# Five-engine fp32 graph-network kernel with hand-placed semaphores: fused column pass with on-chip transposes, then four paired row sweeps with projections and layer norms

A Trainium2 kernel in raw Bass, reviewed for correctness before it was run.

## The reference

~~~python
import numpy as np
import jax
import jax.numpy as jnp
def _softmax(x, axis=-1):
    return jax.nn.softmax(x, axis=axis)
def _gelu(x):
    return jax.nn.gelu(x, approximate=True)
def _silu(x):
    return jax.nn.silu(x)
def _sigmoid(x):
    return jax.nn.sigmoid(x)
def _layernorm(x, axis=-1, eps=1e-05):
    m = jnp.mean(x, axis=axis, keepdims=True)
    v = jnp.var(x, axis=axis, keepdims=True)
    return (x - m) / jnp.sqrt(v + eps)
def _scatter_add(tgt, idx, src, axis=0):
    return tgt.at[idx].add(src)
def _segment_sum(src, seg, n):
    return jax.ops.segment_sum(src, seg, n)
kernel_name = 'mk_adj_resnorm_d2_adj_r2_2e3fe5'
def setup_inputs(seed: int=0):
    np.random.seed(seed)
    _w = jnp.asarray
    def _rec_inputs():
        import jax
        import jax.numpy as jnp
        _gk = jax.random.key(seed)
        x = 0.0001732 + 1 * jax.random.normal(jax.random.fold_in(_gk, 1), (5120, 64), jnp.float32)
        _w = (1.0 + jnp.arange(5120, dtype=jnp.float32)) ** (-0.5)
        _w = _w / _w.mean()
        _pij = jnp.clip(0.003125 * _w[:, None] * _w[None, :], 0.0, 1.0)
        _a = jax.random.uniform(jax.random.fold_in(_gk, 2), (5120, 5120)) < _pij
        _af = _a.astype(jnp.float32)
        _af = _af * jax.random.uniform(jax.random.fold_in(_gk, 3), (5120, 5120), jnp.float32, 0.05, 0.02)
        adj = _af
        return (x, adj)
    x, adj = _rec_inputs()
    def _L0_gnn_setup():
        import jax, jax.numpy as jnp
        import numpy as np
        N_USERS = 2048
        N_ITEMS = 3072
        EMB = 64
        LN_EPS = 1e-05
        key = jax.random.key(seed)
        ks = jax.random.split(key, 10)
        N = N_USERS + N_ITEMS
        ego = jax.random.normal(ks[0], (N, EMB), jnp.float32)
        adj = (jax.random.uniform(ks[1], (N, N), jnp.float32) < 0.01).astype(jnp.float32) * 0.02
        xav = float(np.sqrt(6.0 / (EMB + EMB)))
        W_u = jax.random.uniform(ks[2], (EMB, EMB), jnp.float32, -xav, xav)
        W_i = jax.random.uniform(ks[3], (EMB, EMB), jnp.float32, -xav, xav)
        diag_u = jax.random.uniform(ks[4], (N_USERS,), jnp.float32, 0.99, 1.01)
        diag_i = jax.random.uniform(ks[5], (N_ITEMS,), jnp.float32, 0.99, 1.01)
        par_u = jax.random.uniform(ks[6], (2,), jnp.float32, 0.0, 0.99)
        par_i = jax.random.uniform(ks[7], (2,), jnp.float32, 0.0, 0.99)
        ln_gamma = jnp.ones((EMB,), jnp.float32)
        ln_beta = jnp.zeros((EMB,), jnp.float32)
        return {'ego_embeddings': ego, 'adj': adj, 'W_u': W_u, 'diag_u': diag_u, 'par_u': par_u, 'W_i': W_i, 'diag_i': diag_i, 'par_i': par_i, 'ln_gamma': ln_gamma, 'ln_beta': ln_beta}
    _L0_gnn_all = _L0_gnn_setup()
    _L0_gnn_in = {k: v for k, v in _L0_gnn_all.items() if k in ('W_u', 'diag_u', 'par_u', 'W_i', 'diag_i', 'par_i', 'ln_gamma', 'ln_beta')}
    del _L0_gnn_all
    def _L1_gnn_setup():
        import jax, jax.numpy as jnp
        import numpy as np
        N, F_IN, F_OUT, K = (8192, 64, 64, 3)
        key = jax.random.key(seed)
        k1, k2, k3, k4 = jax.random.split(key, 4)
        x = jax.random.normal(k1, (N, F_IN), dtype=jnp.float32)
        L_tilde = jax.random.normal(k2, (N, N), dtype=jnp.float32) / np.float32(np.sqrt(N))
        stdv = 1.0 / np.sqrt(F_OUT)
        weights = jax.random.uniform(k3, (K + 1, F_IN, F_OUT), dtype=jnp.float32, minval=-stdv, maxval=stdv)
        bias = jax.random.uniform(k4, (F_OUT,), dtype=jnp.float32, minval=-stdv, maxval=stdv)
        return {'x': x, 'L_tilde': L_tilde, 'weights': weights, 'bias': bias}
    _L1_gnn_all = _L1_gnn_setup()
    _L1_gnn_in = {k: v for k, v in _L1_gnn_all.items() if k in ('weights', 'bias')}
    del _L1_gnn_all
    return {'x': x, 'adj': adj, 'L0_gnn_W_u': _L0_gnn_in['W_u'], 'L0_gnn_diag_u': _L0_gnn_in['diag_u'], 'L0_gnn_par_u': _L0_gnn_in['par_u'], 'L0_gnn_W_i': _L0_gnn_in['W_i'], 'L0_gnn_diag_i': _L0_gnn_in['diag_i'], 'L0_gnn_par_i': _L0_gnn_in['par_i'], 'L0_gnn_ln_gamma': _L0_gnn_in['ln_gamma'], 'L0_gnn_ln_beta': _L0_gnn_in['ln_beta'], 'L1_gnn_weights': _L1_gnn_in['weights'], 'L1_gnn_bias': _L1_gnn_in['bias']}
def reference(x, adj, L0_gnn_W_u, L0_gnn_diag_u, L0_gnn_par_u, L0_gnn_W_i, L0_gnn_diag_i, L0_gnn_par_i, L0_gnn_ln_gamma, L0_gnn_ln_beta, L1_gnn_weights, L1_gnn_bias):
    import jax
    import jax.numpy as jnp
    def _L0_gnn_ref(ego_embeddings, adj, W_u, diag_u, par_u, W_i, diag_i, par_i, ln_gamma, ln_beta):
        import jax, jax.numpy as jnp
        import numpy as np
        N_USERS = 2048
        N_ITEMS = 3072
        EMB = 64
        LN_EPS = 1e-05
        nu = diag_u.shape[0]
        res = ego_embeddings
        ego_u = ego_embeddings[:nu]
        ego_i = ego_embeddings[nu:]
        u = par_u[0] * par_u[1] * (diag_u[:, None] * ego_u @ W_u) + ego_u
        i = par_i[0] * par_i[1] * (diag_i[:, None] * ego_i @ W_i) + ego_i
        e = jnp.concatenate([u, i], axis=0)
        h = adj @ (adj.T @ e)
        mu = jnp.mean(h, axis=-1, keepdims=True)
        var = jnp.var(h, axis=-1, keepdims=True)
        out = (h - mu) * jax.lax.rsqrt(var + LN_EPS) * ln_gamma + ln_beta + res
        return out
    def _L1_gnn_ref(x, L_tilde, weights, bias):
        import jax, jax.numpy as jnp
        import numpy as np
        N, F_IN, F_OUT, K = (8192, 64, 64, 3)
        T_prev = x
        out = T_prev @ weights[0]
        T_curr = L_tilde @ x
        out = out + T_curr @ weights[1]
        for k in range(2, K + 1):
            T_next = 2.0 * (L_tilde @ T_curr) - T_prev
            out = out + T_next @ weights[k]
            T_prev, T_curr = (T_curr, T_next)
        return out + bias
    x = _layernorm(x + _L0_gnn_ref(x, adj, L0_gnn_W_u, L0_gnn_diag_u, L0_gnn_par_u, L0_gnn_W_i, L0_gnn_diag_i, L0_gnn_par_i, L0_gnn_ln_gamma, L0_gnn_ln_beta), axis=-1)
    x = _layernorm(x + _L1_gnn_ref(x, adj, L1_gnn_weights, L1_gnn_bias), axis=-1)
    return x
_drawn_inputs = setup_inputs
def setup_inputs(seed=0):
    import zlib
    import numpy as np
    out = dict(_drawn_inputs(seed))
    spreads = {'L0_gnn_ln_gamma': (1.0, 0.2), 'L0_gnn_ln_beta': (0.0, 0.1)}
    factors = {'L0_gnn_diag_u': 8.0, 'L0_gnn_W_i': 6.07, 'L0_gnn_diag_i': 8.0}
    for name, (base, spread) in spreads.items():
        noise = np.random.default_rng([zlib.crc32(name.encode()), seed]).standard_normal(out[name].shape)
        drawn = base * np.exp(spread * noise) if base else spread * noise
        out[name] = jnp.asarray(drawn.astype(out[name].dtype))
    for name, factor in factors.items():
        out[name] = (out[name] * factor).astype(out[name].dtype)
    return out
~~~

## The kernel

A first version; none has passed the check yet.

The kernel computes both residual GNN layers in one launch while streaming the 5120x5120 adjacency as few times as possible. Four of the ten column blocks are transposed on the TensorEngine as they arrive, so their share of `adj @ p` needs no second load, and the last one stays in `kept`. Four row sweeps in alternating direction then multiply each streamed block by two operands at once wherever the next sweep's operand is already known, parking partial sums in `save`. Projections, layer norms and stores are threaded between row units, with every dependency carried by explicit semaphores.

~~~python
import numpy as np
import concourse.bass as bass
import concourse.mybir as mybir
from concourse.alu_op_type import AluOpType as ALU
F32 = mybir.dt.float32
ACT = mybir.ActivationFunctionType
N, D = 5120, 64
USERS = 2048
P = 128
BLK = 512
SUB = BLK // P
NB = N // BLK
TILES = N // P
FUSED = 4
PLAIN = NB - FUSED
RING = NB
EPS = 1e-5
LO, HI = slice(0, D), slice(D, 2 * D)
def unit_of(s, i):
    return NB * s + (i if s % 2 == 0 else NB - 1 - i)
def row_of(u):
    return u // NB, (u % NB if (u // NB) % 2 == 0 else NB - 1 - u % NB)
UNITS = 4 * NB
def row_blocks(s, i):
    if s == 0 and i < PLAIN:
        return ([("single", j, LO, -1) for j in range(i, PLAIN)]
                + [("pair", j, None, unit_of(0, j)) for j in range(i)])
    if s == 0:
        return ([("pair", j, None, unit_of(0, j)) for j in range(PLAIN)]
                + [("single", j, HI, unit_of(0, j)) for j in range(PLAIN, i)])
    if s == 1:
        return ([("single", i, HI, unit_of(0, i))]
                + [("pair", j, None, unit_of(1, j)) for j in range(NB - 1, i, -1)])
    if s == 2:
        return ([("single", i, LO, unit_of(1, i))]
                + [("pair", j, None, unit_of(2, j)) for j in range(i)])
    return [("single", j, HI, unit_of(2, j)) for j in range(NB - 1, i - 1, -1)]
def has(kind, u):
    return any(b[0] == kind for b in row_blocks(*row_of(u)))
def stays(j):
    return j == NB - 1
def dve_sums(u):
    return row_of(u) != (3, 0)
def act_sums(u):
    s, i = row_of(u)
    return {0: i >= PLAIN, 1: i < PLAIN + 1, 2: True, 3: True}[s]
def act_saves(u):
    return row_of(u)[0] < 3 and has("pair", u)
def dve_saves(u):
    s, i = row_of(u)
    return s == 0 and i > PLAIN
def upto(flag, u):
    return sum(flag(v) for v in range(u + 1))
def projection(u):
    s, i = row_of(u)
    return {1: 0, 3: NB}[s] + u % NB
TURN = 2 * NB
COLS = NB
ALL_H = FUSED * NB
EACH = SUB // 2
class Steps:
    def __init__(self, eng, sem):
        self.eng, self.sem, self.base, self.n = eng, sem, 0, 0
    def link(self, ins):
        self.n += 1
        ins.then_inc(self.sem, 1)
        self.eng.wait_ge(self.sem, self.base + self.n)
def projections_in(u):
    if u == 2 * NB:
        return [u - 2, u - 1]
    if u == UNITS:
        return [u - 2, u - 1]
    return [u - 2] if NB <= u - 2 < 2 * NB - 2 or 3 * NB <= u - 2 else []
def build(nc, a_nat, a_tr, x, xT, w_u, w_i, diag, par_u, par_i, gamma, beta, bias, weights, out):
    from contextlib import ExitStack
    ctx = ExitStack()
    with ctx:
        def sb(name, shape):
            return ctx.enter_context(nc.sbuf_tensor(name, shape, F32))
        def sem(name):
            return ctx.enter_context(nc.semaphore(name))
        ring = sb("ring", [P, RING, SUB, BLK])
        kept = sb("kept", [P, NB, SUB, BLK])
        ops = sb("ops", [P, TILES, 2 * D])
        acc = sb("acc", [P, TILES, D])
        save = sb("save", [P, NB, BLK])
        sums = sb("sums", [P, 2, BLK])
        tmp = sb("tmp", [P, SUB, D])
        work = sb("work", [P, SUB, D])
        result = sb("result", [P, SUB, D])
        pfused = sb("pfused", [P, SUB, D])
        feat = sb("feat", [P, BLK])
        ident = sb("ident", [P, P])
        w10_sb, w32_sb = sb("w10_sb", [P, D]), sb("w32_sb", [P, D])
        wu_sb, wi_sb = sb("wu_sb", [D, D]), sb("wi_sb", [D, D])
        gamma_sb, beta_sb, bias_sb = sb("gamma_sb", [P, D]), sb("beta_sb", [P, D]), sb("bias_sb", [P, D])
        diag_sb, par_sb, coef = sb("diag_sb", [P, TILES]), sb("par_sb", [P, 4]), sb("coef", [P, 2])
        stats, mv = sb("stats", [P, SUB, 6]), sb("mv", [P, SUB, 2])
        veps, rstd, minus_half = sb("veps", [P, SUB]), sb("rstd", [P, SUB]), sb("minus_half", [P, SUB])
        xT_sb = save[0:D].rearrange("p b c -> p (b c)")
        bank = [ctx.enter_context(nc.psum_tensor(f"bank{n}", [P, BLK], F32)) for n in range(8)]
        PAIR_BANK, TURN_BANK, PROJ_BANK = 4, 6, 7
        loaded = [sem(f"loaded{n}") for n in range(RING)]
        inputs_in = sem("inputs_in")
        const_step = sem("const_step")
        xw_done = sem("xw_done")
        e_ready = sem("e_ready")
        plain_used = sem("plain_used")
        fused_done = sem("fused_done")
        turned_a, turned_d = sem("turned_a"), sem("turned_d")
        kept_a, kept_d = sem("kept_a"), sem("kept_d")
        col_out = sem("col_out")
        col_turned = sem("col_turned")
        col_ready = sem("col_ready")
        h_done = sem("h_done")
        h_saved = sem("h_saved")
        blocks_used = sem("blocks_used")
        row_done = sem("row_done")
        sum_a, sum_d = sem("sum_a"), sem("sum_d")
        saved_a, saved_d = sem("saved_a"), sem("saved_d")
        row_turned = sem("row_turned")
        row_ready = sem("row_ready")
        pair_turned = sem("pair_turned")
        feat_ready = sem("feat_ready")
        proj_done = sem("proj_done")
        proj_used = sem("proj_used")
        var_ready, rstd_ready = sem("var_ready"), sem("rstd_ready")
        dve_step = sem("dve_step")
        result_ready = sem("result_ready")
        stored = sem("stored")
        block = ctx.enter_context(nc.Block())
        INPUTS = 15
        NORMS = 3 * NB
        def slot_of(b, fused):
            return (2 * b + (not fused)) % RING
        @block.sync
        def _(sp):
            def load(slot, src):
                sp.dma_start(ring[:, slot], src).then_inc(loaded[slot], 16)
            def wait_used(q, b, fused):
                if fused:
                    sp.wait_ge(turned_d, EACH * (NB * q + b + 1))
                else:
                    sp.wait_ge(plain_used, NB * q + b + 1)
            back = RING // 2
            def turn(q, first):
                for b in range(NB):
                    for fused in (True, False):
                        if b >= back:
                            wait_used(q, b - back, fused)
                        elif not first:
                            wait_used(q - 1, b + NB - back, fused)
                        col = q + PLAIN if fused else q
                        load(slot_of(b, fused), a_nat[bass.ds(col * NB + b, 1)].rearrange("o p c -> p (o c)")
                             .rearrange("p (a c) -> p a c", a=SUB))
            turn(0, True)
            with sp.Fori(1, FUSED) as q:
                turn(q, False)
            for c in range(FUSED, PLAIN):
                for b in range(NB):
                    if c == FUSED:
                        wait_used(FUSED - 1, NB - back + b // 2, b % 2 == 0)
                    else:
                        wait_used(c - 1, b, False)
                    load(b, a_nat[c * NB + b].rearrange("p (a c) -> p a c", a=SUB))
            gone = []
            for u in range(UNITS):
                s, i = row_of(u)
                row = row_blocks(s, i)
                for m, (kind, j, half, need) in enumerate(row):
                    if stays(j):
                        continue
                    n = len(gone)
                    if n < RING:
                        wait_used(PLAIN - 1, n, False)
                    else:
                        sp.wait_ge(*gone[n - RING])
                    load(n % RING, a_tr[i * NB + j].rearrange("p (a c) -> p a c", a=SUB))
                    done = sum(g[0] is blocks_used for g in gone)
                    gone.append((row_done, u + 1) if m == len(row) - 1 else (blocks_used, done + 1))
        @block.tensor
        def _(pe):
            def single(into, lhs, rhs, first=True, last=True):
                for a in range(SUB):
                    ins = nc.tensor.matmul(bank[into][LO if a % 2 == 0 else HI, :], lhs(a), rhs(a),
                                           start=first and a < 2, stop=last and a >= 2)
                return ins
            def transposes(into, src):
                for a in range(SUB):
                    ins = nc.tensor.transpose(bank[into][:, a * P:(a + 1) * P], src(a), ident[:, :])
                return ins
            pe.wait_ge(inputs_in, 16 * INPUTS)
            for g in range(TILES // 8):
                w = wu_sb if g * 8 * P < USERS else wi_sb
                for t in range(8):
                    tile = g * 8 + t
                    ins = nc.tensor.matmul(bank[g][:, t * D:(t + 1) * D],
                                           xT_sb[:, tile * P:(tile + 1) * P], w[:, :], start=True, stop=True)
                ins.then_inc(xw_done, 1)
            pe.wait_ge(e_ready, TILES // 8)
            pe.wait_ge(const_step, 3)
            def column_block(b, slot, at, into):
                pe.wait_ge(loaded[slot], at)
                return single(into, lambda a: ops[:, SUB * b + a, HI], lambda a: ring[:, slot, a, :],
                              b == 0, b == NB - 1)
            def turn_column(k, which):
                pe.wait_ge(col_out, k + 1)
                transposes(2 + which, lambda a: sums[:, which, a * P:(a + 1) * P]).then_inc(col_turned, 1)
            def add_h(q, b, first):
                if b == 0:
                    pe.wait_ge(col_ready, 2 * q + 1)
                pe.wait_ge(kept_a, EACH * (NB * q + b + 1))
                pe.wait_ge(kept_d, EACH * (NB * q + b + 1))
                if not (first and b < 2):
                    pe.wait_ge(h_saved, NB * q + b - 1)
                single(PAIR_BANK + b % 2, lambda a: pfused[:, a, :],
                       lambda a: kept[:, b, a, :]).then_inc(h_done, 1)
            def turn_block(q, b, slices, first):
                for k in slices:
                    if not (first and b == 0 and k < 2):
                        pe.wait_ge(kept_d if k % 2 else kept_a, EACH * (NB * q + b) + k // 2)
                    transposes(TURN_BANK + k % 2, lambda a: ring[:, slot_of(b, True), a, k * P:(k + 1) * P]
                               ).then_inc(turned_d if k % 2 else turned_a, 1)
            def turn(q, nth):
                first = nth == 0
                for b in range(NB):
                    at = 16 * (2 * q + 2 * b // RING + 1)
                    if b == 0 and not first:
                        pe.wait_ge(col_out, 2 * q)
                    ins = column_block(b, slot_of(b, True), at, 0)
                    if b == NB - 1:
                        ins.then_inc(fused_done, 1)
                    if b and not first:
                        add_h(q - 1, b - 1, nth == 1)
                    if b:
                        turn_block(q, b - 1, (0, 1), first)
                    column_block(b, slot_of(b, False), at, 1).then_inc(plain_used, 1)
                    if b == 0 and not first:
                        turn_column(2 * q - 2, 0)
                        turn_column(2 * q - 1, 1)
                    if b:
                        turn_block(q, b - 1, (2, 3), first)
                if not first:
                    add_h(q - 1, NB - 1, nth == 1)
                turn_block(q, NB - 1, range(SUB), first)
            turn(0, 0)
            turn(1, 1)
            with pe.Fori(2, FUSED) as q:
                turn(q, 2)
            for c in range(FUSED, PLAIN):
                k = FUSED + c
                pe.wait_ge(col_out, k - 1)
                for b in range(NB):
                    at = 16 * (2 * FUSED + c - FUSED + 1)
                    column_block(b, b, at, k % 2).then_inc(plain_used, 1)
                    if b == 0 and c == FUSED:
                        turn_column(k - 2, 0)
                    if b == 0:
                        turn_column(k - 1, (k - 1) % 2)
                    if b and c == FUSED:
                        add_h(FUSED - 1, b - 1, False)
                if c == FUSED:
                    add_h(FUSED - 1, NB - 1, False)
            state = {"n": 0, "ready": 0}
            def need_row(u):
                if u + 1 > state["ready"]:
                    pe.wait_ge(row_ready, u + 1)
                    state["ready"] = u + 1
            def turn_last(u):
                if u == 0:
                    return turn_column(COLS - 1, 1)
                v = u - 1
                pe.wait_ge(sum_d, upto(dve_sums, v))
                pe.wait_ge(sum_a, upto(act_sums, v)) if upto(act_sums, v) else None
                pe.wait_ge(saved_a, upto(act_saves, v)) if upto(act_saves, v) else None
                transposes(v % 4, lambda a: sums[:, v % 2, a * P:(a + 1) * P]).then_inc(row_turned, 1)
            def project_turn(v):
                w, i = projection(v), row_of(v)[1]
                need_row(v)
                if w:
                    pe.wait_ge(feat_ready, w)
                else:
                    pe.wait_ge(kept_a, EACH * ALL_H)
                transposes(TURN_BANK, lambda a: ops[:, SUB * i + a, :]).then_inc(pair_turned, 1)
            def project(v):
                w = projection(v)
                weights = w10_sb if w < NB else w32_sb
                pe.wait_ge(feat_ready, w + 1)
                if w:
                    pe.wait_ge(proj_used, w)
                else:
                    pe.wait_ge(kept_d, EACH * ALL_H)
                for a in range(SUB):
                    ins = nc.tensor.matmul(bank[PROJ_BANK][:, a * D:(a + 1) * D], feat[:, a * P:(a + 1) * P],
                                           weights[:, :], start=True, stop=True)
                ins.then_inc(proj_done, 1)
            for u in range(UNITS):
                s, i = row_of(u)
                row = row_blocks(s, i)
                if u >= 4:
                    need_row(u - 4)
                elif u < 2:
                    pe.wait_ge(col_out, COLS - 1 + u)
                else:
                    pe.wait_ge(col_ready, COLS - 3 + u)
                singles = [m for m, b in enumerate(row) if b[0] == "single"]
                pairs = [m for m, b in enumerate(row) if b[0] == "pair"]
                if pairs:
                    before = [v for v in range(u) if v % 2 == u % 2 and has("pair", v)]
                    if before:
                        v = before[-1]
                        pe.wait_ge(sum_d, upto(dve_sums, v))
                        pe.wait_ge(saved_a, upto(act_saves, v))
                        if upto(dve_saves, v):
                            pe.wait_ge(saved_d, upto(dve_saves, v))
                    else:
                        pe.wait_ge(h_saved, ALL_H)
                turned, project_at = False, None
                for m, (kind, j, half, need) in enumerate(row):
                    if not turned and (m == 1 or need == u - 1):
                        turn_last(u)
                        turned = True
                        todo = projections_in(u)
                        for v in todo[:-1]:
                            project_turn(v)
                            project(v)
                        if todo:
                            project_turn(todo[-1])
                            project_at = m
                    if need >= 0:
                        need_row(need)
                    if s == 0 and kind == "single" and half == LO:
                        pe.wait_ge(col_ready, COLS if j == PLAIN - 1 else COLS - 1)
                    if stays(j):
                        block_of = lambda a: kept[:, i, a, :]
                    else:
                        slot, times = state["n"] % RING, state["n"] // RING
                        pe.wait_ge(loaded[slot], 16 * (NB + times + 1))
                        block_of = lambda a: ring[:, slot, a, :]
                        state["n"] += 1
                    if kind == "single":
                        ins = single(u % 4, lambda a: ops[:, SUB * j + a, half], block_of,
                                     m == singles[0], m == singles[-1])
                    else:
                        for a in range(SUB):
                            ins = nc.tensor.matmul(bank[PAIR_BANK + u % 2][:, :], ops[:, SUB * j + a, :],
                                                   block_of(a), start=m == pairs[0] and a == 0,
                                                   stop=m == pairs[-1] and a == SUB - 1)
                    if m == len(row) - 1:
                        ins.then_inc(row_done, 1)
                    elif not stays(j):
                        ins.then_inc(blocks_used, 1)
                    if project_at == m:
                        project(projections_in(u)[-1])
                        project_at = None
            turn_last(UNITS)
            for v in projections_in(UNITS):
                project_turn(v)
                project(v)
        @block.scalar
        def _(act):
            def bc(v):
                return v.partition_broadcast(P)
            for to, src in ((xT_sb, xT), (wu_sb[:, :], w_u), (wi_sb[:, :], w_i), (acc[:, :, :], x),
                            (diag_sb[:, 0:USERS // P], diag[0]), (diag_sb[:, USERS // P:], diag[1]),
                            (par_sb[:, 0:2], bc(par_u)), (par_sb[:, 2:4], bc(par_i)),
                            (gamma_sb[:, :], bc(gamma)), (beta_sb[:, :], bc(beta)), (bias_sb[:, :], bc(bias)),
                            (w10_sb[LO, :], weights[1]), (w10_sb[HI, :], weights[0]),
                            (w32_sb[LO, :], weights[3]), (w32_sb[HI, :], weights[2])):
                act.dma_start(to, src).then_inc(inputs_in, 16)
            def copy(to, src):
                return nc.scalar.activation(to, src, ACT.Copy)
            def column_out(k, which, done, at):
                act.wait_ge(done, at)
                if not (isinstance(k, int) and k < 2):
                    act.wait_ge(col_turned, k - 1)
                copy(sums[:, which, :], bank[which][:, :]).then_inc(col_out, 1)
            def keep(q, b, k):
                act.wait_ge(turned_a, EACH * (NB * q + b) + k // 2 + 1)
                copy(kept[:, b, k, :], bank[TURN_BANK][:, :]).then_inc(kept_a, 1)
            def turn(q):
                for b in range(NB - 1):
                    if b == NB - 2:
                        column_out(2 * q, 0, fused_done, q + 1)
                    keep(q, b, 0)
                    if b == NB - 2:
                        column_out(2 * q + 1, 1, plain_used, NB * (q + 1))
                    keep(q, b, 2)
                keep(q, NB - 1, 0)
                keep(q, NB - 1, 2)
            act.wait_ge(e_ready, TILES // 8)
            turn(0)
            with act.Fori(1, FUSED) as q:
                turn(q)
            for c in range(FUSED, PLAIN):
                column_out(FUSED + c, (FUSED + c) % 2, plain_used, NB * (c + 1))
            def feats(u):
                for v in projections_in(u):
                    w = projection(v)
                    act.wait_ge(pair_turned, w + 1)
                    if w:
                        act.wait_ge(proj_done, w)
                    copy(feat[:, :], bank[TURN_BANK][:, :]).then_inc(feat_ready, 1)
            def store(v):
                i = row_of(v)[1]
                act.wait_ge(result_ready, projection(v) - NB + 1)
                act.dma_start(out[:, SUB * i:SUB * (i + 1), :], result[:, :, :]).then_inc(stored, 16)
            for u in range(UNITS):
                s, i = row_of(u)
                feats(u)
                if u >= 3 * NB + 3:
                    store(u - 3)
                act.wait_ge(row_done, u + 1)
                if u < 2:
                    act.wait_ge(col_turned, COLS - 1 + u)
                else:
                    act.wait_ge(row_turned, u - 1)
                single_bank, pair_bank = bank[u % 4], bank[PAIR_BANK + u % 2]
                into = sums[:, u % 2, :]
                if act_sums(u):
                    if s == 0:
                        act.wait_ge(h_saved, ALL_H)
                        ins = copy(into[HI], save[HI, i, :])
                    elif s == 1:
                        ins = copy(into[LO], single_bank[LO, :])
                    elif s == 2:
                        ins = copy(into[HI], single_bank[HI, :])
                    elif i:
                        ins = copy(into[LO], single_bank[LO, :])
                    else:
                        ins = copy(into, single_bank[:, :])
                    ins.then_inc(sum_a, 1)
                if act_saves(u):
                    act.wait_ge(sum_d, upto(dve_sums, u))
                    if upto(act_sums, u):
                        act.wait_ge(sum_a, upto(act_sums, u))
                    if dve_saves(u):
                        ins = copy(save[:, i, :], single_bank[:, :])
                    elif s == 1:
                        ins = copy(save[LO, i, :], pair_bank[LO, :])
                    else:
                        ins = copy(save[HI, i, :], pair_bank[HI, :])
                    ins.then_inc(saved_a, 1)
            store(UNITS - 3)
            feats(UNITS)
            store(UNITS - 2)
            store(UNITS - 1)
            act.wait_ge(stored, 16 * NB)
        @block.vector
        def _(dve):
            steps = Steps(dve, dve_step)
            link = steps.link
            add = lambda to, a, b: nc.vector.tensor_tensor(to, a, b, ALU.add)
            mul = lambda to, a, b: nc.vector.tensor_tensor(to, a, b, ALU.mult)
            dve.wait_ge(inputs_in, 16 * INPUTS)
            mul(coef[:, 0:1], par_sb[:, 0:1], par_sb[:, 1:2])
            link(mul(coef[:, 1:2], par_sb[:, 2:3], par_sb[:, 3:4]))
            for n, part in enumerate((diag_sb[:, 0:USERS // P], diag_sb[:, USERS // P:])):
                ins = nc.vector.tensor_scalar(part, part, coef[:, n:n + 1], None, ALU.mult)
            link(ins)
            for g in range(TILES // 8):
                part = slice(8 * g, 8 * g + 8)
                scaled = sums[:, g % 2, :].rearrange("p (t d) -> p t d", d=D)
                dve.wait_ge(xw_done, g + 1)
                link(mul(scaled, bank[g][:, :].rearrange("p (t d) -> p t d", d=D),
                         diag_sb[:, part].unsqueeze(2).to_broadcast([P, 8, D])))
                add(ops[:, part, HI], scaled, acc[:, part, :]).then_inc(e_ready, 1)
            def halves(n):
                v = bank[n][:, :].rearrange("p (a f) -> p a f", f=2 * D)
                return v[:, :, LO], v[:, :, HI]
            def fold_column(k, which, col, fused):
                dve.wait_ge(col_turned, k + 1)
                low, high = halves(2 + which)
                link(nc.vector.tensor_copy(tmp[:, :, :], high))
                if fused:
                    add(pfused[:, :, :], low, tmp[:, :, :])
                add(ops[:, bass.ds(SUB * col, SUB), LO], low, tmp[:, :, :]).then_inc(col_ready, 1)
                dve.wait_ge(col_ready, k + 1)
            def save_h(q, b, first):
                dve.wait_ge(h_done, NB * q + b + 1)
                share = bank[PAIR_BANK + b % 2][:, :]
                if first:
                    ins = nc.vector.tensor_copy(save[:, b, :], share)
                else:
                    dve.wait_ge(h_saved, NB * (q - 1) + b + 1)
                    ins = add(save[:, b, :], share, save[:, b, :])
                ins.then_inc(h_saved, 1)
            def keep(q, b, k):
                dve.wait_ge(turned_d, EACH * (NB * q + b) + k // 2 + 1)
                nc.vector.tensor_copy(kept[:, b, k, :], bank[TURN_BANK + 1][:, :]).then_inc(kept_d, 1)
            def turn(q, nth):
                for b in range(NB):
                    if b == 0 and nth:
                        fold_column(2 * q - 2, 0, PLAIN + q - 1, True)
                        fold_column(2 * q - 1, 1, q - 1, False)
                    if b:
                        if nth:
                            save_h(q - 1, b - 1, nth == 1)
                        keep(q, b - 1, 1)
                        keep(q, b - 1, 3)
                if nth:
                    save_h(q - 1, NB - 1, nth == 1)
                keep(q, NB - 1, 1)
                keep(q, NB - 1, 3)
            turn(0, 0)
            turn(1, 1)
            done, per = steps.n, 2
            with dve.Fori(2, FUSED) as q:
                steps.base, steps.n = done + per * (q - 2), 0
                turn(q, 2)
                assert steps.n == per
            steps.base, steps.n = 0, done + per * (FUSED - 2)
            fold_column(2 * FUSED - 2, 0, NB - 1, True)
            fold_column(2 * FUSED - 1, 1, FUSED - 1, False)
            for b in range(NB):
                save_h(FUSED - 1, b, False)
            for c in range(FUSED, PLAIN):
                fold_column(FUSED + c, (FUSED + c) % 2, c, False)
            def over_rows(v):
                return v[:, :].unsqueeze(1).to_broadcast([P, SUB, D])
            norms = 0
            def norm(to, src):
                nonlocal norms
                norms += 1
                for a in range(SUB):
                    ins = nc.vector.bn_stats(stats[:, a, :], src[:, a, :])
                link(ins)
                for a in range(SUB):
                    ins = nc.vector.bn_aggr(mv[:, a, :], stats[:, a, :])
                link(ins)
                nc.vector.tensor_scalar(veps[:, :], mv[:, :, 1], EPS, None, ALU.add).then_inc(var_ready, 1)
                dve.wait_ge(rstd_ready, norms)
                for a in range(SUB):
                    ins = nc.vector.tensor_scalar(to[:, a, :], src[:, a, :], mv[:, a, 0:1], rstd[:, a:a + 1],
                                                  ALU.subtract, ALU.mult)
                return ins
            def use_projection(v):
                w, i = projection(v), row_of(v)[1]
                rows = slice(SUB * i, SUB * (i + 1))
                product = bank[PROJ_BANK][:, 0:SUB * D].rearrange("p (a d) -> p a d", d=D)
                dve.wait_ge(proj_done, w + 1)
                if w < NB:
                    link(add(acc[:, rows, :], product, over_rows(bias_sb)))
                    add(acc[:, rows, :], acc[:, rows, :], ops[:, rows, HI]).then_inc(proj_used, 1)
                    dve.wait_ge(proj_used, w + 1)
                else:
                    if w > NB:
                        dve.wait_ge(result_ready, w - NB)
                    add(work[:, :, :], product, acc[:, rows, :]).then_inc(proj_used, 1)
                    dve.wait_ge(proj_used, w + 1)
                    if w > NB:
                        dve.wait_ge(stored, 16 * (w - NB))
                    norm(result, work).then_inc(result_ready, 1)
            for u in range(UNITS):
                s, i = row_of(u)
                rows = slice(SUB * i, SUB * (i + 1))
                dve.wait_ge(row_done, u + 1)
                if u < 2:
                    dve.wait_ge(col_turned, COLS - 1 + u)
                else:
                    dve.wait_ge(row_turned, u - 1)
                single_bank, pair_bank = bank[u % 4], bank[PAIR_BANK + u % 2]
                into = sums[:, u % 2, :]
                if dve_sums(u):
                    end = (LO, HI, LO, HI)[s]
                    part = slice(0, P) if s == 0 and i < PLAIN or s == 1 and i > PLAIN else end
                    if s == 0:
                        dve.wait_ge(h_saved, ALL_H)
                        found = True
                        first = pair_bank[LO, :] if i >= PLAIN else single_bank[:, :]
                    else:
                        found = (s == 1 and i > 0) or (s == 2 and i < NB - 1) or s == 3
                        first = single_bank[part, :]
                        if found:
                            dve.wait_ge(saved_a, upto(act_saves, unit_of(s - 1, i)))
                            if s == 1 and i > PLAIN:
                                dve.wait_ge(saved_d, upto(dve_saves, unit_of(s - 1, i)))
                    if found:
                        ins = add(into[part], first, save[part, i, :])
                    else:
                        ins = nc.vector.tensor_copy(into[part], first)
                    if has("pair", u) and not (s == 0 and i >= PLAIN):
                        link(ins)
                        ins = add(into[end], pair_bank[end, :], into[end])
                    ins.then_inc(sum_d, 1)
                if dve_saves(u):
                    dve.wait_ge(saved_a, upto(act_saves, u))
                    add(save[HI, i, :], pair_bank[HI, :], save[HI, i, :]).then_inc(saved_d, 1)
                dve.wait_ge(row_turned, u + 1)
                low, high = halves(u % 4)
                link(nc.vector.tensor_copy(tmp[:, :, :], high))
                if s == 1:
                    add(ops[:, rows, LO], low, tmp[:, :, :]).then_inc(row_ready, 1)
                else:
                    link(add(work[:, :, :], low, tmp[:, :, :]))
                if s == 0:
                    w_ = work[:, :, :]
                    link(norm(w_, w_))
                    link(mul(w_, w_, over_rows(gamma_sb)))
                    link(add(w_, w_, over_rows(beta_sb)))
                    link(add(w_, w_, acc[:, rows, :]))
                    link(add(w_, w_, acc[:, rows, :]))
                    norm(ops[:, rows, HI], w_).then_inc(row_ready, 1)
                elif s > 1:
                    was = HI if s == 2 else LO
                    nc.vector.scalar_tensor_tensor(ops[:, rows, was], work[:, :, :], 2.0, ops[:, rows, was],
                                                   ALU.mult, ALU.subtract).then_inc(row_ready, 1)
                dve.wait_ge(row_ready, u + 1)
                for v in projections_in(u + 1):
                    use_projection(v)
        @block.gpsimd
        def _(pool):
            nc.gpsimd.memset(minus_half[:, :], -0.5).then_inc(const_step, 1)
            nc.gpsimd.memset(ident[:, :], 0.0).then_inc(const_step, 1)
            pool.wait_ge(const_step, 2)
            nc.gpsimd.affine_select(out=ident[:, :], in_=ident[:, :], compare_op=ALU.not_equal, fill=1.0,
                                    base=0, pattern=[[-1, P]], channel_multiplier=1).then_inc(const_step, 1)
            with pool.Fori(0, NORMS) as n:
                pool.wait_ge(var_ready, n + 1)
                nc.gpsimd.tensor_tensor(rstd[:, :], veps[:, :], minus_half[:, :], ALU.pow).then_inc(rstd_ready, 1)
def kernel(x, adj, L0_gnn_W_u, L0_gnn_diag_u, L0_gnn_par_u, L0_gnn_W_i, L0_gnn_diag_i, L0_gnn_par_i,
           L0_gnn_ln_gamma, L0_gnn_ln_beta, L1_gnn_weights, L1_gnn_bias):
    import concourse.bacc as bacc
    from concourse.bass_utils import run_bass_kernel_spmd
    nc = bacc.Bacc("TRN2", target_bir_lowering=False, num_devices=1, dynamic_dma_scratch_size=1024)
    lay = np.ascontiguousarray
    x, adj = np.asarray(x), np.asarray(adj)
    def blocks(m):
        return lay(m.reshape(NB, SUB, P, NB, BLK).transpose(3, 0, 2, 1, 4)).reshape(NB * NB, P, SUB * BLK)
    def by_partition(v):
        return lay(v.reshape(-1, P).T)
    arrays = {
        "a_nat": blocks(adj), "a_tr": blocks(adj.T),
        "x": lay(x.reshape(TILES, P, D).transpose(1, 0, 2)), "xT": lay(x.T),
        "w_u": lay(L0_gnn_W_u), "w_i": lay(L0_gnn_W_i),
        "diag_u": by_partition(np.asarray(L0_gnn_diag_u)), "diag_i": by_partition(np.asarray(L0_gnn_diag_i)),
        "par_u": lay(L0_gnn_par_u), "par_i": lay(L0_gnn_par_i),
        "gamma": lay(L0_gnn_ln_gamma), "beta": lay(L0_gnn_ln_beta),
        "bias": lay(L1_gnn_bias), "weights": lay(L1_gnn_weights),
    }
    t = {name: nc.dram_tensor(name, a.shape, F32, kind="ExternalInput").ap() for name, a in arrays.items()}
    out = nc.dram_tensor("out", (P, TILES, D), F32, kind="ExternalOutput").ap()
    build(nc, t["a_nat"], t["a_tr"], t["x"], t["xT"], t["w_u"], t["w_i"], (t["diag_u"], t["diag_i"]),
          t["par_u"], t["par_i"], t["gamma"], t["beta"], t["bias"], t["weights"], out)
    r = run_bass_kernel_spmd(nc, [arrays], core_ids=[0])
    return lay(r.results[0]["out"].transpose(1, 0, 2)).reshape(N, D)
~~~

## The check

The check is the build for the chip, then a run in the instruction-level simulator with its race detector on. The run must end, and the outputs must be finite and agree with the reference within bounds. The ways it can end:

A. it passes
B. a data race: two accesses to the same memory (SBUF, PSUM or DRAM) that nothing orders, a PSUM bank conflict among them
C. a semaphore race: a wait that different increments can meet, or an increment or clear that is not ordered with a wait and can change what the wait sees
D. deadlock or hang: instructions wait on each other for ever, whether the build finds the cycle, the simulator stops, or the run times out
E. NaN or inf turns up in an output or on the way
F. wrong values: finite, but they differ from the reference by more than the check allows
G. a read of memory that was never written or still holds another tile's data, or an access out of bounds
H. the build refuses the kernel: no space, an operand or instruction that the hardware rules do not allow, or a check of the builder such as low-precision accumulation
I. the chip stops the program with an error

## The review, before the run

**Capacity.** The SBUF tensors sum to 227,944 bytes per partition, mostly `ring` and `kept` at 81,920 each. The Trainium skill's SBUF page gives 224 KiB active; less the 1,024-byte scratch, 228,352 remain. At most 408 bytes are spare, enough for 32-byte rounding. All eight PSUM banks are named.

**Ring loads.** Each slot gets two loads per fused turn, then one each for columns 4 and 5. This matches `16 * (2 * q + 2 * b // RING + 1)`, then 16·9, 16·10, then `16 * (NB + times + 1)`. A fused slot is reloaded after `turned_d` reaches `EACH * (NB*q+b+1)`, its k=3 transpose and last PE reader. `gone` counts only non-`stays` blocks, as do PE's `blocks_used` increments. No slot has two DMAs in flight.

**Column phase.**
- Banks 0/1 are rewritten only after `col_out` 2q.
- Banks 2/3 are covered by `col_ready` in `add_h`, by `kept_d`, and finally by `h_saved`.
- Banks 4/5 wait for `h_saved` n-1; banks 6/7 wait for `kept_a`/`kept_d`.
- `kept[:, b]` is overwritten after transposes that follow `add_h(q-1, b)` in PE order.
- `pfused` is rewritten only after a `col_turned` that follows all ten of its uses.
- ACT takes `column_out` at b=8, after `keep(q,7,2)`. PE's b=9 work up to `fused_done` and `plain_used` needs nothing later, so no cycle forms.
- `xT_sb` aliases `save`; the first `save_h` follows `h_done`, long after those matmuls.

**Row units.**
- Bank u%4 waits for row u-4. Units 0–3 use `col_out` 9/10 and `col_ready` 9/10.
- Pair banks wait for `sum_d`, `saved_a` and, where needed, `saved_d` of the last pair unit of the same parity.
- `turn_last` always runs by the block whose `need` is u-1. One-block rows (units 10, 20, 30) have that need at m=0. Unit 0 matches through -1.
- Both `sums` halves are always written: `act_sums` and the DVE `part` choice complement each other, including rows 6 to 9 of sweeps 0 and 1, and unit (3,0).
- Partial coverage adds up: j<i from sweep 0, j>i from sweep 1, j<i from sweep 2.

**Projections and stores.** DVE at the end of unit u waits for work PE does in unit u+1 after `turn_last(u+1)`, which needs only completed sums. At the end, `store(37)`, `feats(40)`, `store(38)`, `store(39)` match the `stored` waits of 128 and 144. There are 30 norms, matching Pool's `NORMS`.

**Same-engine order.** DVE chains go through `link`, `col_ready`, `row_ready`, `proj_used`, `result_ready`, `saved_d` or `h_saved`. Reuse of `work` after a final norm is covered by the `tmp` link, and between the last two projections by the `result_ready` wait. Two links per dynamic turn match `per = 2`. ACT waits on `sum_a` before rewriting `save` it has read.

**Layout and numerics.** `a_tr[i*NB+j]` and the transposed `kept` agree. `[w1;w0]` pairs with `[T1;x1]`, and `[w3;w2]` with `[T3;T2]`. `2*work - old` gives both Chebyshev steps. `acc` is added twice for x plus the residual. Everything is fp32, and no DVE instruction has two PSUM tensor inputs.

**Accumulation flags.** `single` starts both partition halves of a bank separately. The Trainium skill's PSUM page says a start clears only the written quadrants, so the HI start leaves the LO sum alone.

**Least trusted.** In sweeps 1–3, `copy(into[LO], single_bank[LO, :])` on ACT can overlap DVE's read of `single_bank[HI, :]` (halves swapped in sweep 2). These share a bank but occupy different quadrants, which that same page allows; a detector keyed by bank alone would object. DVE writes to `ops` LO beside PE reads of HI likewise rely on exact byte overlap. After these come the narrow SBUF margin and the many register-valued waits in the `Fori` bodies.

No open hazard remains in the traced counts.

A 0.62, B 0.11, C 0.03, D 0.05, E 0.01, F 0.05, G 0.03, H 0.09, I 0.01

Forecast: A.

## The result

The version passed the check.

## Why

The run passed as a whole. No earlier try and no run with a part left out is shown, so the accounts of single waits rest on reading the code. Every slip below is "not run".

**Single banks reused for their own transposes.** `turn_last` transposes `sums` back into `bank[v % 4]`, the bank that held the row's single sums. It first waits for `sum_d`, `sum_a` and `saved_a`. In sweep 0, rows 7 to 9, neither engine's sum reads `single_bank`. Its only reader is ACT's `ins = copy(save[:, i, :], single_bank[:, :])`. The `saved_a` wait therefore carries that case alone; without it the transposes could overwrite the bank during the copy.

**ACT and DVE on one single bank.** In sweep 1, rows 0 to 6, ACT reads the LO half and DVE the HI half after the same `row_done`. Nothing orders the two reads, but the halves are different quadrants. The check accepted this. For the pair bank the code does order the readers, because ACT runs `act.wait_ge(sum_d, upto(dve_sums, u))` before it saves.

**Split accumulation.** `start=first and a < 2` starts LO at a=0 and HI at a=1. Later matmuls add to the half they address. Starting only at a=0 would have left HI adding to or replacing old contents according to stale bits, which could give wrong values.

**Fused turns and progress.** ACT runs `column_out(2 * q, 0, fused_done, q + 1)` at b=8. Before it, in ACT order, stand both copies of block 7. PE's b=8 trip ends with `turn_block` of block 7, slices 2 and 3, which needs the first of those copies. PE then reaches b=9 and increments `fused_done`. With `column_out` one trip earlier, at b=7, ACT would wait for `fused_done` before that copy. PE would wait for the copy before b=9, and both would stop.

**Ring slots.** A fused turn makes 20 loads into 10 slots, so each semaphore gains 32 per turn, matching `16 * (2 * q + 2 * b // RING + 1)`. After four turns and two plain columns each stands at 160, and the row phase starts at `16 * (NB + times + 1)` = 176. The reload of a fused slot waits for `turned_d`, raised by slice 3, the block's last reader. Waiting for `plain_used` there would have freed it too soon.

**Operands overwritten in place.** Sweep 2 writes T2 over x1 in `ops` HI while the first projection still needs x1. At unit 20, PE runs `project_turn` for units 18 and 19. DVE overwrites block 0 only after `row_turned` 21, which PE raises in unit 21. DVE's own read of x1 in `use_projection` ends before DVE unit 20 begins.

**The tail.** ACT's order is `store(UNITS - 3)`, `feats(UNITS)`, `store(UNITS - 2)`. Store 38 needs `result_ready` 9, which needs projection 18, which needs the `feat` copies of `feats(UNITS)`. With `store(UNITS - 2)` placed before `feats(UNITS)`, ACT would wait for a result that depends on its own later copy.

**Space.** The declared tensors take 227,944 bytes per partition. The build accepted them.

The evidence does not settle how fine the detector's PSUM tracking is, since one pass shows only that it did not object. It does not show which waits are redundant, how large the numerical error was, or how long the run took.

## On a chip

The Trainium skill's PSUM page reports that two engines in different quadrants of one bank ran clean on trn2, which supports the unordered LO and HI reads. Nothing shown settles the chip's fp32 matmul rounding, the accuracy of the GpSimd `ALU.pow` or the run time; the kernel was not run on a chip.

## The review in hindsight

The forecast of A was right. The deciding step was counting each reuse against real semaphore values: ring loads through 16·9, 16·10 and `16 * (NB + times + 1)`, the ACT placement of `column_out` at b=8, and the tail's `stored` waits of 128 and 144.

It also chose its least trusted place well. The LO and HI reads of one single bank have no order between them, and the review rested them on quadrants instead of inventing a wait. The check raised no objection there.

One sentence is too short for what it claims: "which needs only completed sums". `turn_last` itself also waits for `saved_a`, and the work that DVE awaits also needs `need_row(v)` and ACT's `feat_ready`. These hold, because DVE raises `row_ready` before it enters `use_projection`, and ACT's `feats(u)` follows its sums and saves for unit u-1. The conclusion stands, but the wait chain was not written out in full.

## What to carry to other kernels

When a PSUM bank is reused for a transpose of its own evacuated data, list every reader for every kind of row, since one wait may be the sole guard for a few rows only. When an engine both waits for a late result and feeds that result, write its steps in program order and check that the feeding step comes first. For ring buffers, carry each slot's semaphore value across phase changes with numbers. Two engines reading one PSUM bank at once need different 32-partition quadrants or an explicit order.
